# A change to a kernel

A Trainium2 kernel in raw Bass. Each change is traced through the code before it is run; then its result is given, and at the end why.

## The inputs

From the reference program:

~~~python
kernel_name = 'mk_dlrm_tower_d1_rec_r8_b3b4ac'
~~~

The reference program's inputs, by name, type and shape:

~~~text
dense_ctx: float32 [512, 16]
ids: int32 [512, 40]
tbl_0: float32 [1000, 32]
tbl_1: float32 [125000, 32]
tbl_2: float32 [1250, 32]
tbl_3: float32 [1000, 32]
tbl_4: float32 [12500, 32]
tbl_5: float32 [1000, 32]
tbl_6: float32 [125000, 32]
tbl_7: float32 [12500, 32]
tbl_8: float32 [1250, 32]
tbl_9: float32 [125000, 32]
tbl_10: float32 [1250, 32]
tbl_11: float32 [1250, 32]
tbl_12: float32 [1250, 32]
tbl_13: float32 [1000, 32]
tbl_14: float32 [1000, 32]
tbl_15: float32 [12500, 32]
tbl_16: float32 [1250, 32]
tbl_17: float32 [1250, 32]
tbl_18: float32 [1250, 32]
tbl_19: float32 [1250, 32]
tbl_20: float32 [1250, 32]
tbl_21: float32 [12500, 32]
tbl_22: float32 [1250, 32]
tbl_23: float32 [12500, 32]
tbl_24: float32 [1250, 32]
tbl_25: float32 [1000, 32]
tbl_26: float32 [1250, 32]
tbl_27: float32 [1000, 32]
tbl_28: float32 [12500, 32]
tbl_29: float32 [1250, 32]
tbl_30: float32 [125000, 32]
tbl_31: float32 [125000, 32]
tbl_32: float32 [12500, 32]
tbl_33: float32 [1250, 32]
tbl_34: float32 [1250, 32]
tbl_35: float32 [1000, 32]
tbl_36: float32 [1250, 32]
tbl_37: float32 [1000, 32]
tbl_38: float32 [12500, 32]
tbl_39: float32 [1250, 32]
W_top1: float32 [32, 512]
b_top1: float32 [512]
W_top2: float32 [512, 256]
b_top2: float32 [256]
W_top3: float32 [256, 1]
L0_rec_W: float32 [780, 32, 32]
L0_rec_dense_w: float32 [780, 16]
L0_rec_dense_b: float32 [16]
L0_rec_gamma: float32 [16]
L0_rec_beta: float32 [16]
~~~

## The kernel

This version passes the check below.

~~~python
import numpy as np
import concourse.bass as bass
from concourse import mybir
from contextlib import ExitStack
B, F, E, D = 512, 40, 32, 16
CTX = 16
N1, N2 = 512, 256
LN_EPS = 0.001
P = 128
BT = B // P
R = P // E
G = F // R
ROWS_OF = [sum(range(1, j + 1)) for j in range(G)]
NBR = G * (G + 1) // 2
HALVES = 2
BH = B // HALVES
TH = BH // P
CR = 4
NC = -(-NBR // CR)
RAW = 4
PRODS = 3
LAG = 2
RING = 6
HIGH_BITS = 0xFFFFF000
def build(nc, ids, tables, w_nat, w_dense, dense_b, gamma, beta, ctx_in, w1, b1, w2, b2, w3,
          ident_in, sel_in, out):
    fp32, f32r, i32, u32 = mybir.dt.float32, mybir.dt.float32r, mybir.dt.int32, mybir.dt.uint32
    ALU, ACT, AX = mybir.AluOpType, mybir.ActivationFunctionType, mybir.AxisListType
    with ExitStack() as ctx:
        def sb(name, shape, dt=fp32):
            return ctx.enter_context(nc.sbuf_tensor(name, shape, dt))
        def pb(name, shape, dt=fp32):
            return ctx.enter_context(nc.psum_tensor(name, shape, dt))
        def sem(name):
            return ctx.enter_context(nc.semaphore(name))
        w_stack = sb("w_stack", [P, R, NBR, P], f32r)
        x_stack = sb("x_stack", [P, G, R, BH], f32r)
        xT = sb("xT", [P, 3, BH])
        emb = sb("emb", [P, RING, TH, R, E])
        emb_high = sb("emb_high", [P, TH, R, E])
        emb_parts = sb("emb_parts", [P, TH, R, 2, E], f32r)
        wd_sb = sb("wd_sb", [P, NBR * R, D])
        prod = sb("prod", [P, PRODS, R, BH])
        ids_sb = sb("ids_sb", [P, F, BT], i32)
        ident = sb("ident", [P, P])
        ident_r = sb("ident_r", [P, P], f32r)
        spread = sb("spread", [P, 4 * R + 2, E], f32r)
        early = sb("early", [P, (RAW + 2) * CR * P])
        w_raw = early[:, 0:RAW * CR * P].rearrange("p (u c) -> p u c", u=RAW)
        w_high = early[:, RAW * CR * P:].rearrange("p (u c) -> p u c", u=2)
        w_parts = x_stack[:, G - 2:G].rearrange("p j q b -> p (j q b)").rearrange("p (s u c) -> p s u c", s=2, u=2)
        w_high_r, w_low_r = w_parts[:, 0], w_parts[:, 1]
        w2_sb = early[:, 0:N1 // P * N2].rearrange("p (k n) -> p k n", n=N2)
        a1 = early[:, N1 // P * N2:N1 // P * (N2 + BH)].rearrange("p (k b) -> p k b", b=BH)
        a2 = early[:, N1 // P * (N2 + BH):N1 // P * (N2 + BH) + N2 // P * BH].rearrange("p (k b) -> p k b", b=BH)
        hT = early[:, 5 * CR * P:5 * CR * P + BH]
        catT = early[0:D + CTX, 5 * CR * P + BH:5 * CR * P + 2 * BH]
        y_sb = early[2 * E:2 * E + 1, 5 * CR * P + BH:5 * CR * P + 2 * BH]
        w1_sb = sb("w1_sb", [D + CTX, N1])
        sel = sb("sel", [P, D])
        ones = sb("ones", [1, P])
        db_sb = sb("db_sb", [1, D])
        gcol = sb("gcol", [D + CTX, 1])
        bcol = sb("bcol", [D + CTX, 1])
        b1_sb = sb("b1_sb", [P, N1 // P])
        b2_sb = sb("b2_sb", [P, N2 // P])
        w3_sb = sb("w3_sb", [P, N2 // P])
        h_sb = sb("h_sb", [P, TH, D])
        sq = sb("sq", [P, TH, D])
        total = sb("total", [P, TH])
        mean = sb("mean", [P, TH])
        var = sb("var", [P, TH])
        std = sb("std", [P, TH])
        rstd = sb("rstd", [P, TH])
        eps = sb("eps", [P, 1])
        warm = sb("warm", [P, 1])
        cat = sb("cat", [P, BT, D + CTX])
        t_ps = [pb(f"t_ps{i}", [P, R, BH]) for i in range(2)]
        hT_ps = pb("hT_ps", [P, HALVES, BH])
        x_ps = [pb(f"x_ps{i}", [P, 2, BH]) for i in range(2)]
        top_ps = pb("top_ps", [P, BH])
        ids_in = sem("ids_in")
        gathered = [sem(f"gathered{g}") for g in range(HALVES * G)]
        w_in = [sem(f"w_in{i}") for i in range(RAW)]
        w_high_ready = sem("w_high_ready")
        w_split = sem("w_split")
        w_high_kept = sem("w_high_kept")
        w_spread = sem("w_spread")
        w_kept = {e: sem(f"w_kept_{e}") for e in ("act", "dve")}
        ident_kept = sem("ident_kept")
        ident_in_sb = sem("ident_in_sb")
        consts_in = sem("consts_in")
        top_in = sem("top_in")
        memset_done = sem("memset_done")
        high_ready = sem("high_ready")
        x_split = sem("x_split")
        high_kept = sem("high_kept")
        filled = sem("filled")
        kept = sem("kept")
        t_ready = sem("t_ready")
        prod_ready = sem("prod_ready")
        summed = sem("summed")
        h_copied = sem("h_copied")
        hb_ready = sem("hb_ready")
        ln = sem("ln")
        var_ready = sem("var_ready")
        std_ready = sem("std_ready")
        cat_ready = sem("cat_ready")
        cat_turned = sem("cat_turned")
        catT_ready = sem("catT_ready")
        l1_ready = sem("l1_ready")
        a1_ready = sem("a1_ready")
        l2_ready = sem("l2_ready")
        a2_ready = sem("a2_ready")
        y_ready = sem("y_ready")
        y_kept = sem("y_kept")
        stored = sem("stored")
        block = ctx.enter_context(nc.Block())
        NG = HALVES * G
        NS = HALVES * NBR
        FILLS = 2
        def split_at(J):
            return max(0, J - 4)
        def fill_at(J, k):
            return max(0, J - 2 + k)
        KEPT = 5
        def chunk_rows(c):
            return min(CR, NBR - c * CR)
        def copier(c, q):
            return "act" if q < 2 or (q == 2 and c % 2 == 0) else "dve"
        def copied(engine, c, q):
            return sum(copier(*x) == engine for x in ((d, p) for d in range(c + 1) for p in range(R)) if x <= (c, q))
        def w_bank(q):
            return t_ps[q // 2][:, 2 * (q % 2):2 * (q % 2) + 2, :].rearrange("p a b -> p (a b)")
        def keep_spread(c, engine, copy):
            for q in range(R):
                if copier(c, q) == engine:
                    cols = chunk_rows(c) * P
                    copy(w_stack[:, q, c * CR:c * CR + chunk_rows(c), :].rearrange("p k c -> p (k c)"),
                         w_bank(q)[:, 0:cols], R * c + q + 1)
        CONSTS = 16 * R
        TOP = 16 * 10
        def blocks(I, J):
            return R if I < J else R - 1
        L1, L2 = N1 // P, N2 // P
        PIECES = ([("sums",), ("bias",), ("center",), ("scale",), ("turn",)] + [("layer1", c) for c in range(L1)] +
                  [("layer2", c, k) for c in range(L2) for k in range(L1)] + [("layer3",)])
        TOP_FROM = 18
        def pieces_after(s):
            n = s - NBR - TOP_FROM + 1
            return [PIECES[0]] if s == NBR + LAG - 1 else [PIECES[n]] if 0 < n < len(PIECES) else []
        def top_bank(half, n):
            return x_ps[0][:, 0, :] if half == HALVES - 1 and n % 2 else top_ps[:]
        @block.sync
        def _(sp):
            sp.dma_start(ids_sb[:], ids).then_inc(ids_in, 16)
            sp.dma_start(ident[:], ident_in).then_inc(ident_in_sb, 16)
            for c in range(NC):
                if c >= RAW:
                    sp.wait_ge(w_split, c - RAW + 1)
                sp.dma_start(w_raw[:, c % RAW, 0:chunk_rows(c) * P],
                             w_nat[:, c * CR * P:(c * CR + chunk_rows(c)) * P]).then_inc(w_in[c % RAW], 16)
            for j in range(R):
                sp.dma_start(wd_sb[j * E:(j + 1) * E].rearrange("p k d -> p (k d)"),
                             w_dense[j:j + 1, :].to_broadcast([E, NBR * R * D])).then_inc(consts_in, 16)
            sp.wait_ge(memset_done, 1)
            sp.wait_ge(w_split, NC)
            for dst, src in ((sel[:], sel_in), (db_sb[:], dense_b), (gcol[0:D], gamma),
                             (bcol[0:D], beta), (w1_sb[:], w1), (b1_sb[:], b1),
                             (w2_sb, w2.rearrange("(k p) n -> p k n", p=P)), (b2_sb[:], b2),
                             (w3_sb[:], w3),
                             (cat[:, :, D:], ctx_in.rearrange("(t p) c -> p t c", p=P))):
                sp.dma_start(dst, src).then_inc(top_in, 16)
            for half in range(HALVES):
                sp.wait_ge(y_kept, half + 1)
                sp.dma_start(out[:, half * BH:(half + 1) * BH], y_sb).then_inc(stored, 16)
            sp.wait_ge(stored, 16 * HALVES)
        @block.gpsimd
        def _(pool):
            pool.wait_ge(ids_in, 16)
            for g in range(NG):
                half, J = divmod(g, G)
                if g >= RING:
                    pool.wait_ge(x_split, g - RING + 1)
                    pool.wait_ge(filled, FILLS * (g - RING + 1))
                for t in range(TH):
                    for r in range(R):
                        f = J * R + r
                        pool.indirect_dma_start(
                            emb[:, g % RING, t, r, :], None, tables[f],
                            bass.IndirectOffsetOnAxis(ap=ids_sb[:, f, half * TH + t:half * TH + t + 1], axis=0),
                        ).then_inc(gathered[g], 16)
        @block.scalar
        def _(act):
            def keep_high(g):
                act.wait_ge(high_ready, g + 1)
                if g >= 1:
                    act.wait_ge(filled, FILLS * g)
                act.activation(emb_parts[:, :, :, 0, :], emb_high[:], ACT.Copy).then_inc(high_kept, 1)
            def keep_parts(g):
                act.wait_ge(filled, FILLS * g + 1)
                for u in range(2):
                    for place in range(2):
                        act.activation(x_stack[place * 2 * E:(place + 1) * 2 * E, g % G, u::2, :],
                                       x_ps[0][u * 2 * E:(u + 1) * 2 * E], ACT.Copy).then_inc(kept, 1)
            def keep_xT(g):
                act.wait_ge(filled, FILLS * g + 2)
                if g >= 3:
                    act.wait_ge(prod_ready, NBR * ((g - 3) // G) + ROWS_OF[(g - 3) % G] + (g - 3) % G + 1)
                act.activation(xT[:, g % 3, :], x_ps[1][:, 0, :], ACT.Copy).then_inc(kept, 1)
            def top(half, piece, c=0, k=0):
                if piece == "sums":
                    act.wait_ge(summed, NBR * (half + 1))
                    for q in range(2):
                        act.activation(hT[q * E:q * E + D, :], hT_ps[q * E:q * E + D, half, :],
                                       ACT.Copy).then_inc(h_copied, 1)
                if piece == "center":
                    act.wait_ge(var_ready, half + 1)
                    act.activation(std[:], var[:], ACT.Sqrt, bias=eps[:], scale=1.0 / D).then_inc(std_ready, 1)
                if piece == "turn":
                    act.wait_ge(cat_turned, half + 1)
                    if half == 0:
                        act.wait_ge(top_in, TOP)
                    act.activation(catT, top_ps[0:D + CTX, :], ACT.Identity, bias=bcol[:],
                                   scale=gcol[:]).then_inc(catT_ready, 1)
                if piece == "layer1":
                    act.wait_ge(l1_ready, L1 * half + c + 1)
                    act.activation(a1[:, c, :], top_bank(half, c), ACT.Relu, bias=b1_sb[:, c:c + 1]).then_inc(a1_ready, 1)
                if piece == "layer2" and k == L1 - 1:
                    act.wait_ge(l2_ready, L2 * half + c + 1)
                    act.activation(a2[:, c, :], top_bank(half, c), ACT.Relu, bias=b2_sb[:, c:c + 1]).then_inc(a2_ready, 1)
                if piece == "layer3":
                    act.wait_ge(y_ready, half + 1)
                    if half == 1:
                        act.wait_ge(stored, 16)
                    act.activation(y_sb, top_ps[0:1, :], ACT.Copy).then_inc(y_kept, 1)
            act.wait_ge(memset_done, 1)
            act.activation(warm[:], eps[:], ACT.Sqrt)
            act.wait_ge(ident_in_sb, 16)
            act.activation(ident_r[:], ident[:], ACT.Copy).then_inc(ident_kept, 1)
            for q in range(R):
                rows = slice(q * E, (q + 1) * E)
                act.activation(spread[rows, 4 * q + 2:4 * q + 4, :], ident[rows, rows].unsqueeze(1).to_broadcast([E, 2, E]),
                               ACT.Copy).then_inc(ident_kept, 1)
            def keep_w_high(c):
                act.wait_ge(w_high_ready, c + 1)
                if c >= 2:
                    act.wait_ge(w_spread, R * (c - 1))
                cols = slice(0, chunk_rows(c) * P)
                act.activation(w_high_r[:, c % 2, cols], w_high[:, c % 2, cols], ACT.Copy).then_inc(w_high_kept, 1)
            def copy_w(dst, src, spread_count):
                act.wait_ge(w_spread, spread_count)
                act.activation(dst, src, ACT.Copy).then_inc(w_kept["act"], 1)
            keep_w_high(0)
            for c in range(NC):
                if c + 1 < NC:
                    keep_w_high(c + 1)
                keep_spread(c, "act", copy_w)
            keep_high(0)
            keep_parts(0)
            keep_xT(0)
            s = 0
            for g in range(NG):
                J = g % G
                for I in range(J + 1):
                    if g + 1 < NG:
                        if I == split_at(J):
                            keep_high(g + 1)
                        if I == fill_at(J, 0):
                            keep_parts(g + 1)
                        if I == fill_at(J, 1):
                            keep_xT(g + 1)
                    for piece in pieces_after(s):
                        top(0, *piece)
                    s += 1
            for piece in PIECES:
                top(1, *piece)
        @block.vector
        def _(dve):
            def split_chunk(c):
                cols = slice(0, chunk_rows(c) * P)
                dve.wait_ge(w_in[c % RAW], 16 * (c // RAW + 1))
                if c >= 2:
                    dve.wait_ge(w_high_kept, c - 1)
                    dve.wait_ge(w_split, c - 1)
                dve.tensor_scalar(w_high[:, c % 2, cols].bitcast(u32), w_raw[:, c % RAW, cols].bitcast(u32),
                                  HIGH_BITS, None, ALU.bitwise_and).then_inc(w_high_ready, 1)
                dve.wait_ge(w_high_ready, c + 1)
                if c >= 2:
                    dve.wait_ge(w_spread, R * (c - 1))
                dve.tensor_tensor(w_low_r[:, c % 2, cols], w_raw[:, c % RAW, cols], w_high[:, c % 2, cols],
                                  ALU.subtract).then_inc(w_split, 1)
            def copy_w(dst, src, spread_count):
                dve.wait_ge(w_spread, spread_count)
                dve.tensor_copy(dst, src).then_inc(w_kept["dve"], 1)
            def split_group(g):
                dve.wait_ge(gathered[g], 16 * R * TH)
                if g >= 1:
                    dve.wait_ge(high_kept, g)
                    dve.wait_ge(x_split, g)
                if g >= 1:
                    dve.wait_ge(filled, FILLS * g)
                x = emb[:, g % RING].rearrange("p t r e -> p (t r) e")
                high = emb_high[:].rearrange("p t r e -> p (t r) e")
                parts = emb_parts[:].rearrange("p t r s e -> p (t r) s e")
                dve.tensor_scalar(high.bitcast(u32), x.bitcast(u32), HIGH_BITS, None,
                                  ALU.bitwise_and).then_inc(high_ready, 1)
                dve.wait_ge(high_ready, g + 1)
                dve.tensor_tensor(parts[:, :, 1, :], x, high, ALU.subtract).then_inc(x_split, 1)
            def top(half, piece, c=0, k=0):
                if piece == "sums":
                    dve.wait_ge(summed, NBR * (half + 1))
                    for q in range(2, R):
                        dve.tensor_copy(hT[q * E:q * E + D, :], hT_ps[q * E:q * E + D, half, :]).then_inc(h_copied, 1)
                if piece == "center":
                    hb = top_ps[:, 0:TH * D].rearrange("p (t d) -> p t d", d=D)
                    dve.wait_ge(hb_ready, half + 1)
                    dve.tensor_reduce(total[:], hb, AX.X, ALU.add).then_inc(ln, 1)
                    dve.wait_ge(ln, 5 * half + 1)
                    dve.tensor_scalar(mean[:], total[:], 1.0 / D, None, ALU.mult).then_inc(ln, 1)
                    dve.wait_ge(ln, 5 * half + 2)
                    dve.tensor_tensor(h_sb[:], hb, mean[:].unsqueeze(2).to_broadcast([P, TH, D]),
                                      ALU.subtract).then_inc(ln, 1)
                    dve.wait_ge(ln, 5 * half + 3)
                    dve.tensor_tensor(sq[:], h_sb[:], h_sb[:], ALU.mult).then_inc(ln, 1)
                    dve.wait_ge(ln, 5 * half + 4)
                    dve.tensor_reduce(var[:], sq[:], AX.X, ALU.add).then_inc(var_ready, 1)
                if piece == "scale":
                    dve.wait_ge(std_ready, half + 1)
                    dve.reciprocal(rstd[:], std[:]).then_inc(ln, 1)
                    dve.wait_ge(ln, 5 * half + 5)
                    dve.tensor_tensor(cat[:, half * TH:(half + 1) * TH, 0:D], h_sb[:],
                                      rstd[:].unsqueeze(2).to_broadcast([P, TH, D]), ALU.mult).then_inc(cat_ready, 1)
            dve.memset(spread[:].bitcast(fp32), 0.0)
            dve.memset(ones[:], 1.0)
            dve.memset(gcol[:], 1.0)
            dve.memset(bcol[:], 0.0)
            dve.memset(eps[:], LN_EPS).then_inc(memset_done, 1)
            split_chunk(0)
            for c in range(NC):
                if c + 1 < NC:
                    split_chunk(c + 1)
                keep_spread(c, "dve", copy_w)
            dve.wait_ge(w_high_kept, NC)
            dve.wait_ge(w_split, NC)
            dve.memset(hT, 0.0)
            split_group(0)
            s = 0
            for g in range(NG):
                half, J = divmod(g, G)
                for I in range(J + 1):
                    if I == split_at(J) and g + 1 < NG:
                        split_group(g + 1)
                    dve.wait_ge(t_ready, s + 1)
                    if I == 0:
                        dve.wait_ge(kept, KEPT * (g + 1))
                    if s >= PRODS:
                        dve.wait_ge(summed, s - PRODS + 1)
                    n = blocks(I, J)
                    dve.tensor_tensor(prod[:, s % PRODS, 0:n, :], t_ps[s % 2][:, 0:n, :],
                                      xT[:, g % 3:g % 3 + 1, :].to_broadcast([P, n, BH]), ALU.mult).then_inc(prod_ready, 1)
                    for piece in pieces_after(s):
                        top(0, *piece)
                    s += 1
            for piece in PIECES:
                top(1, *piece)
        @block.tensor
        def _(pe):
            def fill(g, k):
                if g >= 1:
                    pe.wait_ge(kept, KEPT * g - (1 - k))
                if k == 0:
                    pe.wait_ge(x_split, g + 1)
                    pe.wait_ge(high_kept, g + 1)
                for t in range(TH):
                    cols = slice(t * P, (t + 1) * P)
                    if k == 0:
                        for r in range(0, R, 2):
                            last = pe.matmul(x_ps[0][:, r // 2, cols],
                                             emb_parts[:, t, r:r + 2].rearrange("p r s e -> p (r s e)"),
                                             ident_r[:], start=True, stop=True)
                    else:
                        last = pe.transpose(x_ps[1][:, 0, cols],
                                            emb[:, g % RING, t].rearrange("p r e -> p (r e)"), ident[:])
                last.then_inc(filled, 1)
            def sum_step(s):
                half, row = divmod(s, NBR)
                pe.wait_ge(prod_ready, s + 1)
                if row == 0 and half > 0:
                    pe.wait_ge(h_copied, R * half)
                J = max(j for j in range(G) if ROWS_OF[j] <= row)
                for q in range(blocks(row - ROWS_OF[J], J)):
                    final = row == (NBR - 1 if q < R - 1 else NBR - 2)
                    last = pe.matmul(hT_ps[q * E:q * E + D, half, :], wd_sb[:, row * R + q, :], prod[:, s % PRODS, q, :],
                                     start=row == (0 if q < R - 1 else 1), stop=final)
                last.then_inc(summed, 1)
            def top(half, piece, c=0, k=0):
                lag = 2 if half == HALVES - 1 else 1
                if piece == "bias":
                    if half == 0:
                        pe.wait_ge(top_in, TOP)
                    pe.wait_ge(h_copied, R * (half + 1))
                    for t in range(TH):
                        o = top_ps[:, t * D:(t + 1) * D]
                        pe.matmul(o, hT[:, t * P:(t + 1) * P], sel[:], start=True, stop=False)
                        last = pe.matmul(o, ones[:], db_sb[:], start=False, stop=True)
                    last.then_inc(hb_ready, 1)
                if piece == "turn":
                    pe.wait_ge(cat_ready, half + 1)
                    for t in range(TH):
                        last = pe.transpose(top_ps[0:D + CTX, t * P:(t + 1) * P], cat[:, half * TH + t, :], ident[:])
                    last.then_inc(cat_turned, 1)
                if piece == "layer1":
                    if c == 0:
                        pe.wait_ge(catT_ready, half + 1)
                    if c >= lag:
                        pe.wait_ge(a1_ready, L1 * half + c - lag + 1)
                    pe.matmul(top_bank(half, c), w1_sb[:, c * P:(c + 1) * P], catT, start=True,
                              stop=True).then_inc(l1_ready, 1)
                if piece == "layer2":
                    if k == 0 and c == 0:
                        pe.wait_ge(a1_ready, L1 * (half + 1))
                    if k == 0 and c >= lag:
                        pe.wait_ge(a2_ready, L2 * half + c - lag + 1)
                    last = pe.matmul(top_bank(half, c), w2_sb[:, k, c * P:(c + 1) * P], a1[:, k, :],
                                     start=k == 0, stop=k == L1 - 1)
                    if k == L1 - 1:
                        last.then_inc(l2_ready, 1)
                if piece == "layer3":
                    pe.wait_ge(a2_ready, L2 * (half + 1))
                    for k in range(L2):
                        last = pe.matmul(top_ps[0:1, :], w3_sb[:, k:k + 1], a2[:, k, :], start=k == 0,
                                         stop=k == L2 - 1)
                    last.then_inc(y_ready, 1)
            pe.wait_ge(ident_kept, 1 + R)
            for c in range(NC):
                cols = slice(0, chunk_rows(c) * P)
                pe.wait_ge(w_high_kept, c + 1)
                pe.wait_ge(w_split, c + 1)
                for q in range(R):
                    if c >= 1:
                        e = copier(c - 1, q)
                        pe.wait_ge(w_kept[e], copied(e, c - 1, q))
                    pe.matmul(w_bank(q)[:, cols], spread[:, 4 * q + 2:4 * q + 6, :].rearrange("p s e -> p (s e)"),
                              w_high_r[:, c % 2, cols], start=True, stop=False)
                    pe.matmul(w_bank(q)[:, cols], spread[:, 4 * q:4 * q + 4, :].rearrange("p s e -> p (s e)"),
                              w_low_r[:, c % 2, cols], start=False, stop=True).then_inc(w_spread, 1)
            for k in range(FILLS):
                fill(0, k)
            for e in w_kept:
                pe.wait_ge(w_kept[e], copied(e, NC - 1, R - 1))
            s = 0
            for g in range(NG):
                half, J = divmod(g, G)
                for I in range(J + 1):
                    for k in range(FILLS):
                        if I == fill_at(J, k) and g + 1 < NG:
                            fill(g + 1, k)
                    row = ROWS_OF[J] + I
                    if I == 0:
                        pe.wait_ge(kept, KEPT * (g + 1) - 1)
                    if s >= 2:
                        pe.wait_ge(prod_ready, s - 1)
                    for q in range(blocks(I, J)):
                        last = pe.matmul(t_ps[s % 2][:, q, :], w_stack[:, q, row, :], x_stack[:, I, q, :],
                                         start=True, stop=True)
                    last.then_inc(t_ready, 1)
                    if s == LAG:
                        pe.wait_ge(consts_in, CONSTS)
                    if s >= LAG:
                        sum_step(s - LAG)
                    for piece in pieces_after(s):
                        top(0, *piece)
                    s += 1
            for s in range(NS - LAG, NS):
                sum_step(s)
            for piece in PIECES:
                top(1, *piece)
def kernel(**inputs):
    import concourse.bacc as bacc
    from concourse.bass_utils import run_bass_kernel_spmd
    a = {k: np.ascontiguousarray(v) for k, v in inputs.items()}
    arrays = {}
    arrays["ids"] = np.ascontiguousarray(a["ids"].reshape(BT, P, F).transpose(1, 2, 0).astype(np.int32, copy=False))
    for f in range(F):
        arrays[f"tbl_{f}"] = a[f"tbl_{f}"]
    pair = np.full((F, F), -1)
    pair[np.triu_indices(F, 1)] = np.arange(F * (F - 1) // 2)
    w_nat = np.zeros((R, E, NBR, R, E), a["L0_rec_W"].dtype)
    w_dense = np.zeros((R, NBR, R, D), a["L0_rec_dense_w"].dtype)
    for J in range(G):
        for I in range(J + 1):
            for q in range(R):
                for r in range(R):
                    p = pair[I * R + q, J * R + r]
                    if p >= 0:
                        w_nat[q, :, ROWS_OF[J] + I, r, :] = a["L0_rec_W"][p]
                        w_dense[r, ROWS_OF[J] + I, q, :] = a["L0_rec_dense_w"][p]
    arrays["w_nat"] = w_nat.reshape(P, NBR * P)
    arrays["w_dense"] = w_dense.reshape(R, NBR * R * D)
    arrays["dense_b"] = a["L0_rec_dense_b"].reshape(1, D)
    arrays["gamma"] = a["L0_rec_gamma"].reshape(D, 1)
    arrays["beta"] = a["L0_rec_beta"].reshape(D, 1)
    arrays["ctx_in"] = a["dense_ctx"]
    arrays["w1"] = a["W_top1"]
    arrays["b1"] = np.ascontiguousarray(a["b_top1"].reshape(N1 // P, P).T)
    arrays["w2"] = a["W_top2"]
    arrays["b2"] = np.ascontiguousarray(a["b_top2"].reshape(N2 // P, P).T)
    arrays["w3"] = np.ascontiguousarray(a["W_top3"].reshape(N2 // P, P).T)
    arrays["ident_in"] = np.eye(P, dtype=np.float32)
    arrays["sel_in"] = np.concatenate([np.eye(E, D, dtype=np.float32)] * R, axis=0)
    nc = bacc.Bacc("TRN2", target_bir_lowering=False, num_devices=1)
    ap = {n: nc.dram_tensor(n, v.shape, mybir.dt.from_np(v.dtype), kind="ExternalInput").ap() for n, v in arrays.items()}
    out = nc.dram_tensor("out", (B, 1), mybir.dt.float32, kind="ExternalOutput").ap()
    tables = [ap.pop(f"tbl_{f}") for f in range(F)]
    build(nc, tables=tables, out=out.rearrange("b o -> o b"), **ap)
    r = run_bass_kernel_spmd(nc, [arrays], core_ids=[0])
    return r.results[0]["out"]
~~~

## The check

Each version is built for the chip and then run in the instruction-level simulator with its race detector on. The run must end, and the outputs must be finite and agree with the reference within bounds. A version can fail by a data race, a semaphore race, a deadlock, NaN or inf, wrong values, a read of memory that it has not written, or a refusal by the build. The simulator fills memory that was never written with NaN and refuses most reads of bytes that still belong to an earlier tile.

## Change 1, to the kernel above

~~~diff
--- before.py
+++ after.py
@@ -21,6 +21,7 @@
 PRODS = 3
 LAG = 2
 RING = 6
+XT = 4
 HIGH_BITS = 0xFFFFF000
 def build(nc, ids, tables, w_nat, w_dense, dense_b, gamma, beta, ctx_in, w1, b1, w2, b2, w3,
           ident_in, sel_in, out):
@@ -35,16 +36,17 @@
             return ctx.enter_context(nc.semaphore(name))
         w_stack = sb("w_stack", [P, R, NBR, P], f32r)
         x_stack = sb("x_stack", [P, G, R, BH], f32r)
-        xT = sb("xT", [P, 3, BH])
+        xT = sb("xT", [P, XT, BH])
         emb = sb("emb", [P, RING, TH, R, E])
         emb_high = sb("emb_high", [P, TH, R, E])
         emb_parts = sb("emb_parts", [P, TH, R, 2, E], f32r)
         wd_sb = sb("wd_sb", [P, NBR * R, D])
         prod = sb("prod", [P, PRODS, R, BH])
         ids_sb = sb("ids_sb", [P, F, BT], i32)
-        ident = sb("ident", [P, P])
         ident_r = sb("ident_r", [P, P], f32r)
         spread = sb("spread", [P, 4 * R + 2, E], f32r)
+        ident_raw = emb_high[:].rearrange("p t r e -> p (t r e)")[:, 0:P]
+        ident = ident_r[:].bitcast(fp32)
         early = sb("early", [P, (RAW + 2) * CR * P])
         w_raw = early[:, 0:RAW * CR * P].rearrange("p (u c) -> p u c", u=RAW)
         w_high = early[:, RAW * CR * P:].rearrange("p (u c) -> p u c", u=2)
@@ -73,7 +75,6 @@
         std = sb("std", [P, TH])
         rstd = sb("rstd", [P, TH])
         eps = sb("eps", [P, 1])
-        warm = sb("warm", [P, 1])
         cat = sb("cat", [P, BT, D + CTX])
         t_ps = [pb(f"t_ps{i}", [P, R, BH]) for i in range(2)]
         hT_ps = pb("hT_ps", [P, HALVES, BH])
@@ -119,10 +120,20 @@
         NG = HALVES * G
         NS = HALVES * NBR
         FILLS = 2
-        def split_at(J):
-            return max(0, J - 4)
-        def fill_at(J, k):
-            return max(0, J - 2 + k)
+        ORDER = [(half, J, I) for half in range(HALVES) for J in range(G) for I in range(J + 1)]
+        FIRST = [ORDER.index((g // G, g % G, 0)) for g in range(NG)]
+        LAST = [ORDER.index((g // G, g % G, g % G)) for g in range(NG)]
+        HALF_END = [LAST[G - 1], LAST[NG - 1]]
+        AHEAD = 3
+        SPLIT_LEAD, FILL_LEAD = 5, (4, 3)
+        def split_after_chunk(c):
+            return [g for g in range(AHEAD) if c == 4 * (g + 1)]
+        def fill_after_chunk(c):
+            return [g for g in range(AHEAD) if c == min(4 * (g + 1) + 1, NC - 1)]
+        def split_before(s):
+            return [g for g in range(AHEAD, NG) if s == FIRST[g] - SPLIT_LEAD]
+        def fill_before(s, k):
+            return [g for g in range(AHEAD, NG) if s == FIRST[g] - FILL_LEAD[k]]
         KEPT = 5
         def chunk_rows(c):
             return min(CR, NBR - c * CR)
@@ -147,14 +158,14 @@
                   [("layer2", c, k) for c in range(L2) for k in range(L1)] + [("layer3",)])
         TOP_FROM = 18
         def pieces_after(s):
-            n = s - NBR - TOP_FROM + 1
-            return [PIECES[0]] if s == NBR + LAG - 1 else [PIECES[n]] if 0 < n < len(PIECES) else []
+            n = s - HALF_END[0] - LAG - TOP_FROM
+            return [PIECES[0]] if s == HALF_END[0] + LAG else [PIECES[n]] if 0 < n < len(PIECES) else []
         def top_bank(half, n):
             return x_ps[0][:, 0, :] if half == HALVES - 1 and n % 2 else top_ps[:]
         @block.sync
         def _(sp):
             sp.dma_start(ids_sb[:], ids).then_inc(ids_in, 16)
-            sp.dma_start(ident[:], ident_in).then_inc(ident_in_sb, 16)
+            sp.dma_start(ident_raw, ident_in).then_inc(ident_in_sb, 16)
             for c in range(NC):
                 if c >= RAW:
                     sp.wait_ge(w_split, c - RAW + 1)
@@ -205,12 +216,12 @@
                                        x_ps[0][u * 2 * E:(u + 1) * 2 * E], ACT.Copy).then_inc(kept, 1)
             def keep_xT(g):
                 act.wait_ge(filled, FILLS * g + 2)
-                if g >= 3:
-                    act.wait_ge(prod_ready, NBR * ((g - 3) // G) + ROWS_OF[(g - 3) % G] + (g - 3) % G + 1)
-                act.activation(xT[:, g % 3, :], x_ps[1][:, 0, :], ACT.Copy).then_inc(kept, 1)
+                if g >= XT:
+                    act.wait_ge(prod_ready, LAST[g - XT] + 1)
+                act.activation(xT[:, g % XT, :], x_ps[1][:, 0, :], ACT.Copy).then_inc(kept, 1)
             def top(half, piece, c=0, k=0):
                 if piece == "sums":
-                    act.wait_ge(summed, NBR * (half + 1))
+                    act.wait_ge(summed, HALF_END[half] + 1)
                     for q in range(2):
                         act.activation(hT[q * E:q * E + D, :], hT_ps[q * E:q * E + D, half, :],
                                        ACT.Copy).then_inc(h_copied, 1)
@@ -235,12 +246,12 @@
                         act.wait_ge(stored, 16)
                     act.activation(y_sb, top_ps[0:1, :], ACT.Copy).then_inc(y_kept, 1)
             act.wait_ge(memset_done, 1)
-            act.activation(warm[:], eps[:], ACT.Sqrt)
+            act.activation(std[:, 0:1], eps[:], ACT.Sqrt)
             act.wait_ge(ident_in_sb, 16)
-            act.activation(ident_r[:], ident[:], ACT.Copy).then_inc(ident_kept, 1)
+            act.activation(ident_r[:], ident_raw, ACT.Copy).then_inc(ident_kept, 1)
             for q in range(R):
                 rows = slice(q * E, (q + 1) * E)
-                act.activation(spread[rows, 4 * q + 2:4 * q + 4, :], ident[rows, rows].unsqueeze(1).to_broadcast([E, 2, E]),
+                act.activation(spread[rows, 4 * q + 2:4 * q + 4, :], ident_raw[rows, rows].unsqueeze(1).to_broadcast([E, 2, E]),
                                ACT.Copy).then_inc(ident_kept, 1)
             def keep_w_high(c):
                 act.wait_ge(w_high_ready, c + 1)
@@ -256,23 +267,20 @@
                 if c + 1 < NC:
                     keep_w_high(c + 1)
                 keep_spread(c, "act", copy_w)
-            keep_high(0)
-            keep_parts(0)
-            keep_xT(0)
-            s = 0
-            for g in range(NG):
-                J = g % G
-                for I in range(J + 1):
-                    if g + 1 < NG:
-                        if I == split_at(J):
-                            keep_high(g + 1)
-                        if I == fill_at(J, 0):
-                            keep_parts(g + 1)
-                        if I == fill_at(J, 1):
-                            keep_xT(g + 1)
-                    for piece in pieces_after(s):
-                        top(0, *piece)
-                    s += 1
+                for g in fill_after_chunk(c):
+                    keep_parts(g)
+                    keep_xT(g)
+                for g in split_after_chunk(c):
+                    keep_high(g)
+            for s in range(NS):
+                for g in split_before(s):
+                    keep_high(g)
+                for g in fill_before(s, 0):
+                    keep_parts(g)
+                for g in fill_before(s, 1):
+                    keep_xT(g)
+                for piece in pieces_after(s):
+                    top(0, *piece)
             for piece in PIECES:
                 top(1, *piece)
         @block.vector
@@ -309,7 +317,7 @@
                 dve.tensor_tensor(parts[:, :, 1, :], x, high, ALU.subtract).then_inc(x_split, 1)
             def top(half, piece, c=0, k=0):
                 if piece == "sums":
-                    dve.wait_ge(summed, NBR * (half + 1))
+                    dve.wait_ge(summed, HALF_END[half] + 1)
                     for q in range(2, R):
                         dve.tensor_copy(hT[q * E:q * E + D, :], hT_ps[q * E:q * E + D, half, :]).then_inc(h_copied, 1)
                 if piece == "center":
@@ -341,27 +349,25 @@
                 if c + 1 < NC:
                     split_chunk(c + 1)
                 keep_spread(c, "dve", copy_w)
+                for g in split_after_chunk(c):
+                    split_group(g)
             dve.wait_ge(w_high_kept, NC)
             dve.wait_ge(w_split, NC)
             dve.memset(hT, 0.0)
-            split_group(0)
-            s = 0
-            for g in range(NG):
-                half, J = divmod(g, G)
-                for I in range(J + 1):
-                    if I == split_at(J) and g + 1 < NG:
-                        split_group(g + 1)
-                    dve.wait_ge(t_ready, s + 1)
-                    if I == 0:
-                        dve.wait_ge(kept, KEPT * (g + 1))
-                    if s >= PRODS:
-                        dve.wait_ge(summed, s - PRODS + 1)
-                    n = blocks(I, J)
-                    dve.tensor_tensor(prod[:, s % PRODS, 0:n, :], t_ps[s % 2][:, 0:n, :],
-                                      xT[:, g % 3:g % 3 + 1, :].to_broadcast([P, n, BH]), ALU.mult).then_inc(prod_ready, 1)
-                    for piece in pieces_after(s):
-                        top(0, *piece)
-                    s += 1
+            for s, (half, J, I) in enumerate(ORDER):
+                g = half * G + J
+                for ahead in split_before(s):
+                    split_group(ahead)
+                dve.wait_ge(t_ready, s + 1)
+                if I == 0:
+                    dve.wait_ge(kept, KEPT * (g + 1))
+                if s >= PRODS:
+                    dve.wait_ge(summed, s - PRODS + 1)
+                n = blocks(I, J)
+                dve.tensor_tensor(prod[:, s % PRODS, 0:n, :], t_ps[s % 2][:, 0:n, :],
+                                  xT[:, g % XT:g % XT + 1, :].to_broadcast([P, n, BH]), ALU.mult).then_inc(prod_ready, 1)
+                for piece in pieces_after(s):
+                    top(0, *piece)
             for piece in PIECES:
                 top(1, *piece)
         @block.tensor
@@ -381,18 +387,17 @@
                                              ident_r[:], start=True, stop=True)
                     else:
                         last = pe.transpose(x_ps[1][:, 0, cols],
-                                            emb[:, g % RING, t].rearrange("p r e -> p (r e)"), ident[:])
+                                            emb[:, g % RING, t].rearrange("p r e -> p (r e)"), ident)
                 last.then_inc(filled, 1)
             def sum_step(s):
-                half, row = divmod(s, NBR)
+                half, J, I = ORDER[s]
+                row = ROWS_OF[J] + I
                 pe.wait_ge(prod_ready, s + 1)
-                if row == 0 and half > 0:
-                    pe.wait_ge(h_copied, R * half)
-                J = max(j for j in range(G) if ROWS_OF[j] <= row)
-                for q in range(blocks(row - ROWS_OF[J], J)):
-                    final = row == (NBR - 1 if q < R - 1 else NBR - 2)
+                if s == HALF_END[0] + 1:
+                    pe.wait_ge(h_copied, R)
+                for q in range(blocks(I, J)):
                     last = pe.matmul(hT_ps[q * E:q * E + D, half, :], wd_sb[:, row * R + q, :], prod[:, s % PRODS, q, :],
-                                     start=row == (0 if q < R - 1 else 1), stop=final)
+                                     start=row == (0 if q < R - 1 else 1), stop=row == (NBR - 1 if q < R - 1 else NBR - 2))
                 last.then_inc(summed, 1)
             def top(half, piece, c=0, k=0):
                 lag = 2 if half == HALVES - 1 else 1
@@ -408,7 +413,7 @@
                 if piece == "turn":
                     pe.wait_ge(cat_ready, half + 1)
                     for t in range(TH):
-                        last = pe.transpose(top_ps[0:D + CTX, t * P:(t + 1) * P], cat[:, half * TH + t, :], ident[:])
+                        last = pe.transpose(top_ps[0:D + CTX, t * P:(t + 1) * P], cat[:, half * TH + t, :], ident)
                     last.then_inc(cat_turned, 1)
                 if piece == "layer1":
                     if c == 0:
@@ -445,33 +450,30 @@
                               w_high_r[:, c % 2, cols], start=True, stop=False)
                     pe.matmul(w_bank(q)[:, cols], spread[:, 4 * q:4 * q + 4, :].rearrange("p s e -> p (s e)"),
                               w_low_r[:, c % 2, cols], start=False, stop=True).then_inc(w_spread, 1)
-            for k in range(FILLS):
-                fill(0, k)
+                for g in fill_after_chunk(c):
+                    for k in range(FILLS):
+                        fill(g, k)
             for e in w_kept:
                 pe.wait_ge(w_kept[e], copied(e, NC - 1, R - 1))
-            s = 0
-            for g in range(NG):
-                half, J = divmod(g, G)
-                for I in range(J + 1):
-                    for k in range(FILLS):
-                        if I == fill_at(J, k) and g + 1 < NG:
-                            fill(g + 1, k)
-                    row = ROWS_OF[J] + I
-                    if I == 0:
-                        pe.wait_ge(kept, KEPT * (g + 1) - 1)
-                    if s >= 2:
-                        pe.wait_ge(prod_ready, s - 1)
-                    for q in range(blocks(I, J)):
-                        last = pe.matmul(t_ps[s % 2][:, q, :], w_stack[:, q, row, :], x_stack[:, I, q, :],
-                                         start=True, stop=True)
-                    last.then_inc(t_ready, 1)
-                    if s == LAG:
-                        pe.wait_ge(consts_in, CONSTS)
-                    if s >= LAG:
-                        sum_step(s - LAG)
-                    for piece in pieces_after(s):
-                        top(0, *piece)
-                    s += 1
+            for s, (half, J, I) in enumerate(ORDER):
+                for k in range(FILLS):
+                    for g in fill_before(s, k):
+                        fill(g, k)
+                row = ROWS_OF[J] + I
+                if I == 0:
+                    pe.wait_ge(kept, KEPT * (half * G + J + 1) - 1)
+                if s >= 2:
+                    pe.wait_ge(prod_ready, s - 1)
+                for q in range(blocks(I, J)):
+                    last = pe.matmul(t_ps[s % 2][:, q, :], w_stack[:, q, row, :], x_stack[:, I, q, :],
+                                     start=True, stop=True)
+                last.then_inc(t_ready, 1)
+                if s == LAG:
+                    pe.wait_ge(consts_in, CONSTS)
+                if s >= LAG:
+                    sum_step(s - LAG)
+                for piece in pieces_after(s):
+                    top(0, *piece)
             for s in range(NS - LAG, NS):
                 sum_step(s)
             for piece in PIECES:
~~~

### Trace

1. Hunks in order.
- `XT = 4`; `xT` grows from 3 to 4 slots.
- `ident` and `warm` are dropped. `ident_raw` becomes a view of `emb_high`, and `ident` a bitcast of `ident_r`.
- `split_at`/`fill_at` give way to `ORDER`, `FIRST`, `LAST`, `HALF_END`, `AHEAD = 3`, `SPLIT_LEAD, FILL_LEAD = 5, (4, 3)` and four schedule functions.
- `pieces_after` has a new offset. The identity DMA now lands in `ident_raw`.
- ACT: `keep_xT` and "sums" waits, the warm-up into `std[:, 0:1]`, identity reads from `ident_raw`, the new schedule.
- DVE: "sums" wait, groups split between chunks, a new main loop.
- PE: transposes take `ident`, `sum_step` is rewritten, fills run after chunks and at `fill_before(s, k)`.

2. Space. `xT` adds 1024 bytes per partition; `ident` gives back 512 and `warm` 4.
- w_stack 112640, x_stack 40960, xT 4096, emb 6144, emb_high 1024, emb_parts 2048: 166912.
- wd_sb 14080, prod 12288, ids 640, ident_r 512, spread 2304, early 12288: 209024.
- w1 2048, sel 64, ones 512, db 64, h_sb and sq 256, cat 512: 212480.
- The eleven small columns take 84 bytes raw, giving 212564, or 352 bytes if each is padded to 32, giving 212832.

The Trainium skill (SBUF) puts the usable size near 208 KiB, which is 212992. It fits, narrowly.

3. Is `ident_raw` overwritten by `split_group(0)` before ACT has read it? DVE reaches that call after `keep_spread(4, "dve", ...)`, whose `dve.wait_ge(w_spread, spread_count)` needs PE matmuls. PE issued those only after `pe.wait_ge(ident_kept, 1 + R)`, so all five ACT reads have completed. The view is 128 of `emb_high`'s 256 columns, so it is in bounds.

4. `ident` is written under the name `ident_r`. The values 0 and 1 survive the f32r copy, and PE waits `ident_kept` 5 before any transpose. Operands are fp32 against an fp32 view, in SBUF, with a PSUM output, and the shapes are unchanged. `std[:, 0:1]` is written early by ACT. The next `std` write follows `var_ready`, which descends from `ident_kept`, incremented by a later ACT instruction. Closed.

5. Prologue, with NC = 14. Splits come after chunks 4, 8, 12 and fills after 5, 9, 13.
- Group 0: DVE raises `high_ready` and `x_split` to 1, ACT raises `high_kept` to 1, PE after chunk 5 raises `filled` to 2, ACT raises `kept` to 5.
- Group 1: the split needs `filled` 2, available since chunk 5. `fill(1, 0)` needs `kept` 4.
- Group 2: the split needs `filled` 4, and the fill follows chunk 13, giving `filled` 6 and `kept` 15.

Does `keep_parts` touch live `w_parts`? Those live in `x_stack` slots 8 and 9, while groups 0 to 2 write slots 0 to 2. No overlap.

6. FIRST = 0, 1, 3, 6, 10, 15, 21, 28, 36, 45, 55, 56, 58, 61, 65, 70, ... Group 3: split at s=1, fill 0 at s=2, fill 1 at s=3. The split needs `filled` 6, which is there. `keep_parts(3)` waits `filled` 7 and `keep_xT(3)` waits 8. PE at s=6 wants `kept` 19, which is met. Group 4 uses s=5, 6, 7, and its `xT` slot 0 waits `prod_ready` LAST[0]+1 = 1. Group 9 uses s=40, 41, 42 and leaves `filled` 20 and `kept` 50. No interleaving so far, since neighbouring starts are at least 4 apart.

7. The half boundary is different: FIRST[10]=55 and FIRST[11]=56 are one step apart, FIRST[12]=58 two steps. The schedule is:
- split: group 10 at 50, group 11 at 51, group 12 at 53.
- fill 0: group 10 at 51, group 11 at 52, group 12 at 54.
- fill 1: group 10 at 52, group 11 at 53, group 12 at 55.

Thus the split of group 11 falls at s=51, before fill 1 of group 10. Do the counts, which assume both fills of a group precede the next group, tolerate that?

8. ACT by hand.
- s=50: `keep_high(10)` waits `high_ready` 11 and `filled` 20. Both arrive, so `high_kept` = 11.
- s=51: the loop runs `split_before` first, so `keep_high(11)` comes before `keep_parts(10)`. It has `act.wait_ge(high_ready, g + 1)` = 12 and `act.wait_ge(filled, FILLS * g)` = 22.

DVE at s=51 enters `split_group(11)`. It waits `high_kept` 11 and `x_split` 11, both met, then `filled` 22 before the `tensor_scalar` that would raise `high_ready` to 12. So DVE and ACT both need `filled` 22.

9. PE by hand.
- s=51: `fill(10, 0)` waits `kept` 49, `x_split` 11 and `high_kept` 11, all met, and raises `filled` to 21. The step's matmuls need `prod_ready` 50, which DVE's steps up to s=49 supply.
- s=52: the outer loop is over k, so `fill(11, 0)` comes ahead of `fill(10, 1)`. It begins with `pe.wait_ge(kept, KEPT * g - (1 - k))` = 54. That needs the four increments of `keep_parts(10)` above `kept` 50. It would next need `x_split` 12 and `high_kept` 12.

`keep_parts(10)` sits behind `keep_high(11)` on ACT's queue.

10. Can anything else supply the missing increment? `filled` is raised only by `last.then_inc(filled, 1)` in `fill`. It stands at 20 + 1 = 21, and the 22nd must come from PE, stopped in `fill(11, 0)`. `kept` is raised only by ACT's `keep_parts` and `keep_xT`. The cycle is ACT `filled` 22 → PE `kept` 54 → ACT `keep_parts(10)`. DVE is blocked too at `filled` 22.

11. Remaining places. "sums" still waits 55 and 110. `pieces_after` starts later by two steps, PIECES[17] at s=91, the same on all engines. `sum_step`'s `h_copied` wait moves to s=55, matching the old row 0 of half 1. `x_stack` slot 0 is rewritten by `keep_parts(10)` only after `filled` 21, incremented after PE's s=45 read. None of these fails before s=51.

12. Forecast: the prologue and the first 51 steps should run cleanly. Then ACT, DVE and PE are expected to stop for good around steps 51 and 52, with `filled` at 21 and `kept` at 50. Every schedule meets this, because the waits rest on fixed counts and per-engine program order. No earlier race was found; the tightest other point is space, which fits by a small margin.

Verdict before the run: it deadlocks (chance of passing: 3 in 100).

### Result

The version deadlocked.

~~~text
DeadlockException: Deadlock detected!
simulate(): machine quiescent with 7 timeline(s) still parked — deadlock:
  Core 0: DVE waits for PE, PE waits for ACT, ACT waits for DVE.
  Core 0: DVE is stuck at I-1371 (TensorScalarPtr, kernel.py:314): filled (Sem139) is 21 and must be >= 22. PE I-2460 (Matmult, kernel.py:385) would add 1, but comes 4 instructions after I-2456, where PE is stuck; 18 more instructions would add to it.
  Core 0: PE is stuck at I-2456 (EventSemaphore, just before kernel.py:385): kept (Sem140) is 50 and must be >= 54. ACT I-842 (Activation, kernel.py:215) would add 1, but comes 2 instructions after I-839, where ACT is stuck; 49 more instructions would add to it.
  Core 0: ACT is stuck at I-839 (EventSemaphore, just before kernel.py:210): high_ready (Sem136) is 11 and must be >= 12. DVE I-1371 (TensorScalarPtr, kernel.py:314) would add 1, but DVE is stuck at it; 8 more instructions would add to it.
  Core 0: SP is stuck at I-95 (DMACopy, kernel.py:187): y_kept (Sem157) is 0 and must be >= 1. ACT I-955 (Activation, kernel.py:247) would add 1, but comes 81 instructions after I-839, where ACT is stuck; 1 more instruction would add to it.
  Core 0: PL is stuck at I-509 (RegisterMove, just before kernel.py:200): filled (Sem139) is 21 and must be >= 22. PE I-2460 (Matmult, kernel.py:385) would add 1, but comes 4 instructions after I-2456, where PE is stuck; 18 more instructions would add to it.
~~~

## Trying a fix

Steps 7 to 10 found it: DVE at kernel.py:314 needs filled 22 against 21, PE needs kept 54 against 50, and ACT parks on high_ready 12 instead of filled 22. Groups 10 to 12 need three separate steps each, so earlier due steps must cascade backwards.

~~~diff
--- before.py
+++ after.py
@@ -125,4 +125,5 @@
         LAST = [ORDER.index((g // G, g % G, g % G)) for g in range(NG)]
         HALF_END = [LAST[G - 1], LAST[NG - 1]]
+        DUE = [min(FIRST[h] - (1 + FILLS) * (h - g) for h in range(g, NG)) for g in range(NG)]
         AHEAD = 3
         SPLIT_LEAD, FILL_LEAD = 5, (4, 3)
@@ -132,7 +133,7 @@
             return [g for g in range(AHEAD) if c == min(4 * (g + 1) + 1, NC - 1)]
         def split_before(s):
-            return [g for g in range(AHEAD, NG) if s == FIRST[g] - SPLIT_LEAD]
+            return [g for g in range(AHEAD, NG) if s == DUE[g] - SPLIT_LEAD]
         def fill_before(s, k):
-            return [g for g in range(AHEAD, NG) if s == FIRST[g] - FILL_LEAD[k]]
+            return [g for g in range(AHEAD, NG) if s == DUE[g] - FILL_LEAD[k]]
         KEPT = 5
         def chunk_rows(c):
~~~

DUE becomes 52, 55, 58, 61 for groups 10 to 13, so their splits fall at 47, 50, 53, 56 and every second fill precedes the next split. Group 10 now overwrites x_stack slot 0 after fill 0 at step 48, still past its last read at 45; slots 1 and 2 are also free. The xT waits are on finished steps, and memory is unchanged. The second half and its top pieces have not yet run, so a hidden fault there is the remaining risk. Chance of passing: 90 in 100.

The patched version passed the check.

The pass confirms the cure; it was not run on a chip. "Groups 10 to 12 need three separate steps each" and "must cascade backwards" overstate it: a split may share the previous group's second fill step, so group 11 could split at s=52 instead, with its fills at s=53 and 54 and each step of group 12 one later than its fixed lead gave. The cascade adds that spacing, gives up the fixed leads and moves group 10's split from s=50 to 47. No other place needs mending.

## Why change 1 failed

The waits of a split and a fill on `filled` and `kept` assume that both fills of a group precede the next group's split and fills. At the half boundary `fill(11, 0)` comes before `fill(10, 1)` on PE, and `keep_high(11)` before `keep_parts(10)` on ACT, so each increment that is needed sits behind a wait that depends on it. Both follow from the code. Before the change, only group g+1 was handled within g's steps, in that order. A chip would likely hang too (not run): the Trainium skill's page on hangs lists unsatisfiable semaphore waits as a cause.

The trace in hindsight. The trace's forecast was right; steps 7 to 9 decided it. The space total and the leads at the boundary recount as written. Step 10 names a cycle that the waits do contain, from ACT at `filled` 22 to PE, but it is not where ACT stops: the message has ACT one wait earlier, at `high_ready` 12, behind DVE at `filled` 22, so DVE is part of the reported cycle and not only "blocked too". In step 11 `pieces_after` does not start later as a whole: "sums" stays at s=56, and only the pieces after it move by two steps. Step 4 gives no ground for saying that 0 and 1 "survive the f32r copy". That doubt and the narrow space of step 2 are settled for the simulator's check by the patched version, which keeps the same buffers and views.

To carry over. When per-group work moves from a nested loop to fixed leads on a flat step index, list the steps of neighbouring groups where the starts lie closest, here across the half boundary, and check that counted waits still see the groups in order on every engine.
